# A change to a kernel

A Trainium2 kernel in raw Bass. Each change is traced through the code before it is run; then its result is given, and at the end why.

## The inputs

The reference program's inputs, by name, type and shape:

~~~text
L0_attn_inp: float32 [4, 2048, 512]
L0_attn_W_in: float32 [512, 2048]
L0_attn_conv_w: float32 [4, 1, 1024]
L0_attn_conv_b: float32 [1024]
L0_attn_W_x: float32 [1024, 32]
L0_attn_W_dt: float32 [1024, 1024]
L0_attn_b_dt: float32 [1024]
L0_attn_W_out: float32 [1024, 512]
L0_attn_A: float32 [1024, 16]
L0_attn_D: float32 [1024]
L0_ffn_W_r: float32 [512, 512]
L0_ffn_W_k: float32 [512, 512]
L0_ffn_W_v: float32 [512, 512]
L0_ffn_mu_r: float32 [512]
L0_ffn_mu_k: float32 [512]
~~~

## The kernel

This version passes the check below. Parts that the changes do not touch are left out, as marked.

~~~python
from contextlib import ExitStack
import concourse.bass as bass
from concourse import mybir
F32 = mybir.dt.float32
F32R = mybir.dt.float32r
ALU = mybir.AluOpType
ACT = mybir.ActivationFunctionType
P = 128
BATCH, SEQ, DM = 4, 2048, 512
DI, DS, KC = 1024, 16, 4
EPS = 1e-5
NB = DM // P
ND = DI // P
PAD_L, PAD_R = 1, 2
FT = 512
FJ = FT // P
# ... lines 17 to 23 left out
MC = SEQ // T
SG = 2
SD = 1
NG = DS // SG
NU = NG * ND
# ... lines 29 to 37 left out
def ffn_phase(nc, name, x_in, w_r, w_k, w_v, mu_r, mu_k, out, ahead, hT_pad=None):
# ... lines 39 to 41 left out
    with ExitStack() as ctx:
# ... lines 43 to 50 left out
        half = sb("half", [P, FJ])
# ... lines 52 to 143 left out
        def _(sp):
# ... lines 145 to 165 left out
            def body(b, c, i, left):
                if mixer and left == 2:
                    sp.wait_ge(s_xr, BATCH * FC)
                    sp.wait_ge(s_out, 16 * i)
                    for half in range(2):
                        columns = slice(half * DI, (half + 1) * DI)
# ... lines 172 to 194 left out
        def _(pool):
            nc.gpsimd.memset(ident[:, :], 0.0).then_inc(s_id, 1)
            nc.gpsimd.memset(half[:, :], -0.5).then_inc(s_id, 1)
# ... lines 198 to 203 left out
            def power(which, k):
                pool.wait_ge(s_ve, k + 1)
                nc.gpsimd.tensor_tensor(rstd[:, which], ve[:, which], half[:, :], ALU.pow).then_inc(s_rs, 1)
# ... lines 207 to 331 left out
        def _(dve):
# ... lines 333 to 358 left out
            def mixed(i, slot, n, lo, hi, done, low):
# ... lines 360 to 365 left out
                elif not (isinstance(i, int) and i == 0):
# ... lines 367 to 381 left out
            def centre(half):
                for c in range(2 * half, 2 * half + 2):
# ... lines 384 to 454 left out
        def _(pe):
            M = nc.tensor
            def turn_weights(nth, of=range(NB)):
                for g, n, c in groups(nth, of):
# ... lines 459 to 462 left out
                    elif nth == 1:
# ... lines 464 to 475 left out
            def turn1(i):
                def bank(f):
                    if f >= 2:
                        pe.wait_ge(s_tc, NB * i + f - 1)
                    elif isinstance(i, int) and i < 2:
                        pe.wait_ge(s_wc, (2 * i + 1) * NB - 1 + f)
                    elif mixer and not (isinstance(i, int) and i < 3):
# ... lines 483 to 486 left out
            def turn2(i, blocks=range(NB)):
                def bank(f):
                    if f >= 2:
                        pe.wait_ge(s_t2c, NB * i + f - 1)
                    elif isinstance(i, int) and i >= BATCH * FC - 2:
# ... lines 492 to 545 left out
            def w_in_means(half):
                for c in range(2 * half, 2 * half + 2):
                    if half:
# ... lines 549 to 576 left out
def mixer_phase(nc, hT_pad, xs_in, ahead, w_dt, w_out, w_k, mu_r, mu_k, bc_dram, w_in_dram, out):
# ... lines 578 to 581 left out
    LAST = BATCH * MC - 1
    with ExitStack() as ctx:
# ... lines 584 to 588 left out
        w_in_sb, w_x_sb = ahead.w_in, ahead.w_x
        cs = ahead.w_in.rearrange("p f (h s t) -> p (f h) s t", s=SG, t=T)
        w_u = sb("w_u", [P, NB, P])
        w_z = sb("w_z", [P, NB, P])
        w_d = sb("w_d", [P, ND, P])
        w_o = sb("w_o", [P, NW, DM])
        cw, cb, bdt, d_sb, a_sb = ahead.cw, ahead.cb, ahead.bdt, ahead.d, ahead.a
        hst = sb("hst", [P, ND, DS])
        hT = [ahead.hT0, sb("hT1", [P, NB, TH])]
        u = sb("u", [P, 2, ND, T])
        en = sb("en", [P, T])
        dl = sb("dl", [P, NL, T])
        du = sb("du", [P, 2, T])
        gy = sb("gy", [P, 2, ND, T])
        bs = sb("bs", [P, NG, SG, T])
        dbu = sb("dbu", [P, NM, SG, T])
        hc = sb("hc", [P, NC, SD, T])
        hx = sb("hx", [P, NX2, SD, T])
        hp = sb("hp", [P, NH, SG - SD, T])
        xo = sb("xo", [P, 2, DM])
        yt = sb("yt", [P, T])
        bc = yt[0:2 * DS, :]
        xl = hT[(LAST - 1) % 2]
        w_last = u[:, (LAST - 1) % 2]
        ps_y = [ctx.enter_context(nc.psum_tensor(f"mx_ps_y{n}", [P, 512], F32)) for n in range(2)]
        ps_c = ctx.enter_context(nc.psum_tensor("mx_ps_c", [P, 512], F32))
        ps_da = [ctx.enter_context(nc.psum_tensor(f"mx_ps_da{n}", [P, SD, T], F32)) for n in range(NA)]
        ps_m = [ctx.enter_context(nc.psum_tensor(f"mx_ps_m{n}", [P, 512], F32)) for n in range(NP)]
        s_id = sem("ident_made")
        s_wv = ahead.s_wv
        s_ws = sem("w_in_stored")
        s_wu = sem("w_in_slice_loaded")
        s_wz = sem("w_gate_slice_loaded")
        s_wd = sem("w_dt_slice_loaded")
        s_wo = [sem(f"w_out_slice_loaded{n}") for n in range(NW)]
        s_wl = sem("last_w_out_loaded")
        s_ht = [ahead.s_h0, sem("hT_loaded1")]
        s_pi = sem("input_in_psum")
        s_pz = sem("gate_in_psum")
        s_pb = sem("bc_in_psum")
        s_pd = sem("dt_in_psum")
        s_pq = sem("out_part_summed")
        s_po = sem("last_out_summed")
        s_c0 = sem("conv_tap0")
        s_cv = sem("conv_steps")
        s_cq = sem("conv_ready")
        s_u = sem("u_ready")
        s_bc = sem("bc_copied")
        s_bcd = sem("bc_stored")
        s_bl = [sem(f"b_loaded{n}") for n in range(NG // 2)]
        s_cl = [sem(f"c_loaded{n}") for n in range(NG // 2)]
        s_abs = sem("dt_abs")
        s_rl = sem("dt_relu")
        s_en = sem("dt_exp")
        s_sp = sem("dt_log")
        s_dl = sem("delta_ready")
        s_du = sem("du_ready")
        s_m1 = sem("dbu_ready")
        s_da = sem("da_ready")
        s_sc = sem("scanned")
        s_kd = sem("psum_state_kept")
        s_st = sem("sbuf_state_kept")
        s_m2 = sem("psum_states_times_c")
        s_m2x = sem("second_psum_states_times_c")
        s_rcx = sem("second_psum_states_summed")
        s_kdx = sem("second_psum_state_kept")
        s_pr = sem("sbuf_states_times_c")
        s_rc = sem("psum_states_summed")
        s_r = sem("sbuf_states_summed")
        s_zc = sem("z_copied")
        s_zs = sem("z_silu")
        s_yt = sem("y_token_major_copied")
        s_yd = sem("skip_in_psum")
        s_yb = sem("y_turned_back")
        s_g = sem("gated")
        s_x = sem("xs_loaded")
        s_xl = sem("last_xs_loaded")
        s_bz = sem("bc_cleared")
        s_ri = sem("residual_in_psum")
        s_o = sem("out_ready")
# ... lines 669 to 714 stand in the diff
            return sum(m < n for m in ALL_IN_PSUM)
        def step_to(n):
            k = 1
            while n - k in ALL_IN_PSUM:
                k += 1
            return k
        def last_in_sbuf(n):
            while n % NU in ALL_IN_PSUM:
                n -= 1
            return n
        def is0(i):
            return isinstance(i, int) and i == 0
        def due(units, n, i, lag=0):
            shifts = [s for s in (2, 1, 0, -1) if not isinstance(i, int) or 0 <= i + s <= LAST]
            return [(b, s) for s in shifts for b, at in enumerate(units) if at + lag == n - NU * s]
        def due_before(units, n, lag=0):
            return [(b, c) for c in (1, 0) for b, at in enumerate(units) if at + lag + NU * c == n]
        def due_after(units, n, lag=0):
            return [b for b, at in enumerate(units) if at + lag == NU + n]
        def y_sum(b):
            return ps_y[b % 2]
        def last_bank(j):
            return (ps_m[0], ps_m[1], ps_c, ps_y[0])[j]
        def in_bank(c, q):
            return ps_m[q % 2 if is0(c) else 0]
        def over_chunks(eng, prologue, body, epilogue=None):
            if prologue:
                prologue()
            for c in range(MC):
                body(c, c % 2, c == 0)
            with eng.Fori(1, BATCH - 1) as b:
                for c in range(MC):
                    body(MC * b + c, c % 2, c == 0)
            for c in range(MC):
                body(MC * (BATCH - 1) + c, c % 2, c == 0)
            if epilogue:
                epilogue()
        @block.sync
        def _(sp):
            def load_hT(b, c, par):
                sp.dma_start(hT[par][:, :, :], hT_pad[:, :, bass.ds(ROW * b + T * c, TH)]).then_inc(s_ht[par], 16)
            def spread(g, dst, done, first):
                rows = bc_dram[first + SG * g:first + SG * (g + 1), :].rearrange("s t -> (s t)")
                sp.dma_start(dst[:, g].rearrange("p s t -> p (s t)"),
                             rows.unsqueeze(0).to_broadcast([P, SG * T])).then_inc(done[g // 2], 16)
            def store_bc(i):
                sp.wait_ge(s_bc, 16 * (i + 1))
                sp.dma_start(bc_dram[:, :], bc[:, :]).then_inc(s_bcd, 16)
            def load_tile(i, j):
                sp.dma_start(xo[:, j % 2, :], xs_v[i][:, j, :]).then_inc(s_x, 16)
            def store_tile(i, j):
                sp.wait_ge(s_o, TJ * i + (j + 1))
                sp.dma_start(out_v[i][:, j, :], xo[:, j % 2, :]).then_inc(s_out, 16)
                if j < 2:
                    sp.wait_ge(s_out, 16 * (TJ * i + (j + 1)))
                    load_tile(i, j + 2)
                elif not (isinstance(i, int) and i == LAST - 1):
                    sp.wait_ge(s_out, 16 * (TJ * i + (j + 1)))
                    load_tile(i + 1, j - 2)
            def chunk(i, par, b_next, c_next):
                if not is0(i):
                    for j in range(TJ - 1):
                        store_tile(i - 1, j)
                sp.wait_ge(s_pz, ND * (i + 1))
                if not (isinstance(i, int) and i + 2 > LAST):
                    load_hT(b_next, c_next, par)
                else:
                    sp.dma_start(xl[:, :, 0:DM], xs_v[LAST]).then_inc(s_xl, 16)
                if not is0(i):
                    store_tile(i - 1, TJ - 1)
                store_bc(i + 1)
                sp.wait_ge(s_bcd, 16 * (i + 2))
                for g in range(NG):
                    sp.wait_ge(s_m1, NU * i + NU - NG + g + 1)
                    spread(g, bs, s_bl, 0)
                for g in range(NG):
                    sp.wait_ge(s_m2, NU * i + NU - NG + g + 1)
                    sp.wait_ge(s_pr, NU * i + NU - NG + g + 1)
                    spread(g, cs, s_cl, DS)
            load_hT(0, 1, 1)
# ... lines 795 to 803 left out
            sp.wait_ge(s_pi, NI)
            sp.wait_ge(s_ws, 16 * NB)
            for g in range(NG):
# ... lines 807 to 820 left out
            store_tile(LAST - 1, 0)
            sp.wait_ge(s_yb, ND * LAST)
            sp.wait_ge(s_du, ND * LAST)
            sp.dma_start(w_last[:, :, :], w_out_v).then_inc(s_wl, 16)
            for j in range(1, TJ):
                store_tile(LAST - 1, j)
# ... lines 827 to 829 left out
            sp.wait_ge(s_m2, NU * LAST + NU - NG + 4)
            sp.wait_ge(s_pr, NU * LAST + NU - NG + 4)
            sp.dma_start(ahead.tokens(0), out.rearrange("b (c j p) d -> (b c) p j d", c=FC, p=P)[0]).then_inc(ahead.s_x0, 16)
            sp.dma_start(ahead.tokens(1), w_k.rearrange("(o p) c -> p o c", p=P)).then_inc(ahead.s_wk, 16)
            for j in range(TJ):
                sp.wait_ge(s_o, TJ * LAST + (j + 1))
                sp.dma_start(out_v[LAST][:, j, :], xl[:, j, 0:DM]).then_inc(s_out, 16)
        @block.gpsimd
        def _(pool):
# ... lines 839 to 847 left out
            def times_b(i, n, k):
                b, g = divmod(n, NG)
# ... lines 850 to 853 left out
                if not (is0(i) and n < NM):
# ... lines 855 to 861 left out
            def times_c_sbuf(c, n):
                b, g = divmod(n, NG)
# ... lines 864 to 873 left out
            def prologue():
                for n in range(EARLIEST, 0):
                    for b, c in due_before(ADD_AT, n):
                        add_log(c, b)
                    for b, c in due_before(DU_AT, n):
                        delta_u(c, c, b)
            def body(i, par, first):
                for n in range(NU):
                    if is0(i) and n < 2:
                        times_b(i, n, 1)
                    elif n % 2 == 0:
                        times_b(i, n, 2)
                    for bb, s in due(DU_AT, n, i):
                        delta_u(i + s, (par + s) % 2, bb)
                    for m, s in due(TIMES_AT, n, i):
                        times_c(i + s, TIMES[m])
                    for bb, s in due(ADD_AT, n, i):
                        add_log(i + s, bb)
            def epilogue():
                for n in range(NU):
                    for m in due_after(TIMES_AT, n):
                        times_c(LAST, TIMES[m])
            over_chunks(pool, prologue, body, epilogue)
        @block.scalar
        def _(act):
            A = nc.scalar
            def load_w_u(c, b):
                if b == 0 and isinstance(c, int) and c == 1:
                    act.wait_ge(s_ws, 16 * NB)
                act.wait_ge(s_pi, NI * c + 2 * b)
                A.dma_start(w_u[:, :, :], w_in_dram[b]).then_inc(s_wu, 16)
            def load_w_z(c, b):
                if is0(c) and b == 0:
# ... lines 907 to 910 left out
            def load_w_d(c, b):
                if not (is0(c) and b == 0):
                    act.wait_ge(s_pd, ND * c + b)
                A.dma_start(w_d[:, :, :], w_dt_v[:, :, b * P:(b + 1) * P]).then_inc(s_wd, 16)
            def load_w_o(c, m):
                if isinstance(c, int) and c == LAST:
                    return
                if not (is0(c) and m < NW):
                    act.wait_ge(s_pq, TJ * ND * c + (m - NW + 1))
                A.dma_start(w_o[:, m % NW, :], w_out_v[:, m % ND, :]).then_inc(s_wo[m % NW], 16)
            def first_tap(c, cp, q):
                b, h = divmod(q, 2)
                act.wait_ge(s_pi, NI * c + (q + 1))
                if not (isinstance(c, int) and c < 2):
                    act.wait_ge(s_du, ND * (c - 2) + (b + 1))
                A.activation(u[:, cp, b, h * TI:(h + 1) * TI], in_bank(c, q)[:, 0:TI], ACT.Identity, bias=cb[:, b:b + 1],
                             scale=cw[:, 0, b:b + 1]).then_inc(s_c0, 1)
            def silu_u(c, cp, k):
                q = u[:, cp, SB * k:SB * (k + 1), :]
                act.wait_ge(s_cq, NI * c + 2 * SB * (k + 1))
                A.activation(q, q, ACT.Silu).then_inc(s_u, SB)
            def copy_y(c, b):
                act.wait_ge(s_r, NU * c + NG * (b + 1))
                if not (is0(c) and b == 0):
                    act.wait_ge(s_yb, ND * c + b)
                if b == 6 and not (isinstance(c, int) and c == LAST):
# ... lines 937 to 967 left out
            def copy_bc(c):
                act.wait_ge(s_pb, c + 1)
                if not is0(c):
                    act.wait_ge(s_yb, ND * (c - 1) + 6)
                    act.wait_ge(s_bcd, 16 * c)
                A.activation(bc[:, :], ps_c[0:2 * DS, :], ACT.Copy).then_inc(s_bc, 16)
            def relu(c, b):
                act.wait_ge(s_pd, ND * c + (b + 1))
                if not (is0(c) and b == 0):
                    act.wait_ge(s_dl, ND * c + b)
                A.activation(en[:, :], ps_m[1][:, :], ACT.Abs, bias=bdt[:, b:b + 1]).then_inc(s_abs, 1)
                A.activation(dl[:, b % NL, :], ps_m[1][:, :], ACT.Relu, bias=bdt[:, b:b + 1]).then_inc(s_rl, 1)
            def exp_neg(c, b):
                act.wait_ge(s_abs, ND * c + (b + 1))
                A.activation(en[:, :], en[:, :], ACT.Exp, scale=-1.0).then_inc(s_en, 1)
            def log(c, b):
                act.wait_ge(s_en, ND * c + (b + 1))
                A.activation(en[:, :], en[:, :], ACT.Ln, bias=1.0).then_inc(s_sp, 1)
            def keep(c, n):
                if in_psum(2 * n + 1):
                    return
                b, g = divmod(n, NG)
                act.wait_ge(s_sc, 2 * (NU * c + n + 1))
                A.activation(hst[:, b, SG * g + SD:SG * (g + 1)], hp[:, n % NH, :, T - 1], ACT.Copy).then_inc(s_st, step_to(n))
            def before(p):
                return max(q for q in range(p - 2 * NU, p) if DA_BANK[q % (2 * NU)] == DA_BANK[p])
            def bank_scanned(i, p):
                if not is0(i) or before(p) >= 0:
                    act.wait_ge(s_sc, 2 * NU * i + (before(p) + 1))
            def keep_psum(i, p):
                m = before(p)
                if is0(i) and m < 0:
                    return
                n = m // 2
                b, g = divmod(n % NU, NG)
                if m % 2 == 0:
                    act.wait_ge(s_m2, NU * i + (n + 1))
                    A.activation(hst[:, b, SG * g:SG * g + SD], ps_da[DA_BANK[p]][:, :, T - 1], ACT.Copy).then_inc(s_kd, 1)
                    act.wait_ge(s_kd, NU * i + (n + 1))
                else:
                    act.wait_ge(s_m2x, NE * i + extra(n) + 1)
                    A.activation(hst[:, b, SG * g + SD:SG * (g + 1)], ps_da[DA_BANK[p]][:, :, T - 1], ACT.Copy).then_inc(s_kdx, 1)
                    act.wait_ge(s_kdx, NE * i + extra(n) + 1)
            def decay(i, p):
                if in_psum(before(p)):
                    keep_psum(i, p)
                else:
                    bank_scanned(i, p)
                n, half = divmod(p, 2)
                b, g = divmod(n, NG)
                for k in range(SD):
                    s = SG * g + SD * half + k
                    ins = A.activation(ps_da[DA_BANK[p]][:, k, :], dl[:, b % NL, :], ACT.Exp, scale=a_sb[:, b, s:s + 1])
                ins.then_inc(s_da, 1)
            def prologue():
                load_w_d(0, 0)
                act.wait_ge(s_wv, 16 * 6)
                A.preload_act_table_set("silu_and_others")
                for n in range(EARLIEST, 0):
                    for b, c in due_before(IN_AT, n, TAPS):
                        first_tap(c, c, b)
                    if n == RELU_AT[0]:
                        A.preload_act_table_set("natural_log_exp_and_others")
                    for b, c in due_before(RELU_AT, n):
                        relu(c, b)
                        exp_neg(c, b)
                    for b, c in due_before(LOG_AT, n):
                        log(c, b)
                    for b, c in due_before(GATE_AT, n, ZCOPY):
                        copy_z(c, c, b)
                    for b, c in due_before(CLEAR_AT, n):
                        clear_bc(c)
                    for b, c in due_before(BC_COPY_AT, n):
                        copy_bc(c)
                    for b, c in due_before(WU_AT, n):
                        if c == 1:
                            load_w_u(c, b)
                    for b, c in due_before(WZ_AT, n):
                        load_w_z(c, b)
                    for b, c in due_before(WD_AT, n):
                        if b > 0:
# ... lines 1049 to 1077 stand in the diff
                        clear_bc(i + s)
                    for bb, s in due(BC_COPY_AT, n, i):
                        copy_bc(i + s)
                    for j, s in due(EVAC_AT, n, i):
                        copy_out(i + s, j)
                    for j, s in due(RES_AT, n, i):
                        if not (isinstance(i, int) and i + s == LAST):
                            residual(i + s, j)
                    for bb, s in due(RELU_AT, n, i):
                        exp_neg(i + s, bb)
                    for bb, s in due(LOG_AT, n, i):
                        log(i + s, bb)
                    for bb, s in due(WU_AT, n, i):
                        load_w_u(i + s, bb)
                    for bb, s in due(WZ_AT, n, i):
                        load_w_z(i + s, bb)
                    for bb, s in due(WD_AT, n, i):
# ... lines 1095 to 1111 stand in the diff
            over_chunks(act, prologue, body, epilogue)
        @block.vector
        def _(dve):
            V = nc.vector
            def conv(c, cp, q, step):
                b, h = divmod(q, 2)
                x = u[:, cp, b, h * TI:(h + 1) * TI]
                if step == 1:
                    dve.wait_ge(s_c0, NI * c + (q + 1))
                else:
                    dve.wait_ge(s_cv, (KC - 2) * NI * c + ((KC - 2) * q + step - 1))
                V.scalar_tensor_tensor(out=x, in0=in_bank(c, q)[:, step:step + TI], scalar=cw[:, step, b:b + 1],
                                       in1=x, op0=ALU.mult, op1=ALU.add).then_inc(s_cq if step == KC - 1 else s_cv, 1)
            def gated(c, cp, b):
                q = gy[:, cp, b, :]
                dve.wait_ge(s_zs, ND * c + (b + 1))
                dve.wait_ge(s_yb, ND * c + (b + 1))
                V.tensor_tensor(q, y_sum(b)[:, :], q, ALU.mult).then_inc(s_g, 1)
            def last_residual(j):
                dve.wait_ge(s_po, j + 1)
                dve.wait_ge(s_xl, 16)
                V.tensor_tensor(xl[:, j, 0:DM], last_bank(j)[:, :], xl[:, j, 0:DM], ALU.add).then_inc(s_o, 1)
            def scan(i, n, half, first):
                b, g = divmod(n, NG)
                p = 2 * n + half
                s = half
                dve.wait_ge(s_da, 2 * NU * i + (p + 1))
                da = ps_da[DA_BANK[p]][:, 0, :]
                V.tensor_tensor_scan(da if in_psum(p) else hp[:, n % NH, 0, :], da, dbu[:, n % NM, s, :],
                                     0.0 if first else hst[:, b, SG * g + s:SG * g + s + 1],
                                     ALU.mult, ALU.add).then_inc(s_sc, 1)
            def times_c(i, n):
                b, g = divmod(n, NG)
                dve.wait_ge(s_sc, 2 * NU * i + (2 * n + 1))
                if b == 0:
                    dve.wait_ge(s_cl[g // 2], 32 * (i + 1))
                if not (is0(i) and n < NC):
                    dve.wait_ge(s_rc, NU * i + (n - NC + 1))
                V.tensor_tensor(hc[:, n % NC, :, :], ps_da[DA_BANK[2 * n]][:, :, :], cs[:, g, 0:SD, :],
                                ALU.mult).then_inc(s_m2, 1)
            def times_c_second(i, n):
                g, e = n % NG, extra(n)
                dve.wait_ge(s_sc, 2 * NU * i + (2 * n + 2))
                if not (is0(i) and e < NX2):
                    dve.wait_ge(s_rcx, NE * i + (e - NX2 + 1))
                V.tensor_tensor(hx[:, e % NX2, :, :], ps_da[DA_BANK[2 * n + 1]][:, :, :], cs[:, g, SD:SG, :],
                                ALU.mult).then_inc(s_m2x, 1)
            def prologue():
                dve.wait_ge(s_wv, 16 * 6)
                for n in range(EARLIEST, 0):
                    for q, c in due_before(IN_AT, n, TAPS):
                        for step in range(1, KC):
                            conv(c, c, q, step)
            def finish(i, par, n):
                for b, s in due(YG_AT, n, i):
                    gated(i + s, (par + s) % 2, b)
            def taps(i, par, n, step):
                for q, s in due(IN_AT, n, i, TAPS):
                    conv(i + s, (par + s) % 2, q, step)
            def body(i, par, first):
                for n in range(NU):
                    if not first:
                        dve.wait_ge(s_st, NU * i + last_in_sbuf(n - NU) + 1)
                        if n == 0:
                            dve.wait_ge(s_kd, NU * i - 2)
                        if n == NU - 2:
                            dve.wait_ge(s_kd, NU * i)
                        if n in ALL_IN_PSUM[:1]:
                            dve.wait_ge(s_kdx, NE * i)
                    dve.wait_ge(s_m1, NU * i + (n + 1))
                    if not (is0(i) and n < NH):
                        dve.wait_ge(s_r, NU * i + last_in_sbuf(n - NH) + 1)
                    scan(i, n, 0, first)
# ... lines 1185 to 1195 stand in the diff
            def epilogue():
                for n in range(NU):
                    for b in due_after(YG_AT, n):
                        gated(LAST, LAST % 2, b)
                for j in range(TJ):
                    last_residual(j)
            over_chunks(dve, prologue, body, epilogue)
        @block.tensor
        def _(pe):
            M = nc.tensor
            def input_product(c, cp, q):
                b, h = divmod(q, 2)
                if is0(c):
                    if q >= 2:
                        pe.wait_ge(s_cq, q - 1)
                else:
                    pe.wait_ge(s_cq, NI * c + q)
                    if h == 0:
                        pe.wait_ge(s_wu, 16 * (ND * (c - 1) + b + 1))
                if q == 0:
                    pe.wait_ge(s_ht[cp], 8 * (c - cp) + 16)
                for f in range(NB):
                    w = w_in_sb[:, f, b * P:(b + 1) * P] if is0(c) else w_u[:, f, :]
                    ins = M.matmul(in_bank(c, q)[:, 0:TIH], w, hT[cp][:, f, h * TI:h * TI + TIH],
                                   start=(f == 0), stop=(f == NB - 1))
                ins.then_inc(s_pi, 1)
            def gate_product(c, cp, b):
                if is0(c) and b == 0:
                    pe.wait_ge(s_cq, NI)
                else:
                    pe.wait_ge(s_rl, ND * c + b)
                pe.wait_ge(s_wz, 16 * (ND * c + b + 1))
                for f in range(NB):
                    ins = M.matmul(ps_m[1][:, :], w_z[:, f, :], hT[cp][:, f, PAD_L:PAD_L + T],
                                   start=(f == 0), stop=(f == NB - 1))
                ins.then_inc(s_pz, 1)
            def bc_product(c, cp, part):
                ks = BC_K[part]
                if part == 0:
                    pe.wait_ge(s_bz, c + 1)
                pe.wait_ge(s_u, ND * c + (ks[-1] + 1))
                for k in ks:
                    ins = M.matmul(ps_c[0:2 * DS, :], w_x_sb[:, k, :], u[:, cp, k, :],
                                   start=False, stop=(k == ND - 1), skip_group_check=True)
                if ks[-1] == ND - 1:
                    ins.then_inc(s_pb, 1)
            def dt_product(c, cp, b, part):
                ks = DT_K[part]
                if part == 0:
                    pe.wait_ge(s_zc, ND * c + (b + 1))
                    pe.wait_ge(s_wd, 16 * (ND * c + b + 1))
                pe.wait_ge(s_u, ND * c + (ks[-1] + 1))
                for k in ks:
                    ins = M.matmul(ps_m[1][:, :], w_d[:, k, :], u[:, cp, k, :],
                                   start=(k == 0), stop=(k == ND - 1), skip_group_check=True)
                if ks[-1] == ND - 1:
                    ins.then_inc(s_pd, 1)
            def out_product(c, cp, m):
                j, b = divmod(m, ND)
                if b == 0:
                    pe.wait_ge(s_ri, TJ * c + (j + 1))
                if j == 0:
                    pe.wait_ge(s_g, ND * c + (b + 1))
                pe.wait_ge(s_wo[m % NW], 16 * (TJ * ND // NW * c + m // NW + 1))
                M.matmul(ps_c[:, :], gy[:, cp, b, j * P:(j + 1) * P], w_o[:, m % NW, :],
                         start=False, stop=(b == ND - 1), skip_group_check=True).then_inc(s_pq, 1)
            def last_out_product(j, b0, b1):
                if b0 == 0:
                    if j == 0:
                        pe.wait_ge(s_wl, 16)
                    elif j == 1:
                        pe.wait_ge(s_rl, ND * (LAST + 1))
                    elif j == 2:
                        pe.wait_ge(s_o, TJ * LAST)
                    else:
                        pe.wait_ge(s_g, ND * LAST + ND - 1)
                pe.wait_ge(s_g, ND * LAST + b1)
                for b in range(b0, b1):
                    ins = M.matmul(last_bank(j)[:, :], gy[:, LAST % 2, b, j * P:(j + 1) * P], w_last[:, b, :],
                                   start=(b == 0), stop=(b == ND - 1), skip_group_check=True)
                if b1 == ND:
                    ins.then_inc(s_po, 1)
            def turn_onto(b, pair, first):
                for k in range(SD):
                    for j in range(TJ):
                        ins = M.matmul(y_sum(b)[:, j * P:(j + 1) * P], pair[:, k, j * P:(j + 1) * P], ident[:, :],
                                       is_transpose=True, start=(first and k == 0 and j == 0), stop=False,
                                       skip_group_check=True)
                return ins
            def sum_psum_states(c, n):
                b, g = divmod(n, NG)
                if g == 0 and not (is0(c) and b < 2):
                    pe.wait_ge(s_g, ND * c + (b - 1))
                pe.wait_ge(s_m2, NU * c + (n + 1))
                turn_onto(b, hc[:, n % NC], g == 0).then_inc(s_rc, 1)
            def sum_states(c, n):
                b = n // NG
                if n in ALL_IN_PSUM:
                    e = extra(n)
                    pe.wait_ge(s_m2x, NE * c + e + 1)
                    turn_onto(b, hx[:, e % NX2], False).then_inc(s_rcx, 1)
                else:
                    pe.wait_ge(s_pr, NU * c + (n + 1))
                    turn_onto(b, hp[:, n % NH], False).then_inc(s_r, step_to(n))
            def turn_back(c, b):
                pe.wait_ge(s_yd, ND * c + (b + 1))
                for j in range(TJ):
                    ins = M.matmul(y_sum(b)[:, j * P:(j + 1) * P], yt[:, j * P:(j + 1) * P], ident[:, :],
                                   is_transpose=True, start=False, stop=(j == TJ - 1), skip_group_check=True)
                ins.then_inc(s_yb, 1)
            def prologue():
                for n in range(EARLIEST, 0):
                    for m, c in due_before(DT_AT, n):
                        dt_product(c, c, m // 3, m % 3)
                    for m, c in due_before(BC_AT, n):
                        pe.wait_ge(s_wv, 16 * 6)
                        bc_product(c, c, m)
                    for b, c in due_before(GATE_AT, n):
                        gate_product(c, c, b)
                    for q, c in due_before(IN_AT, n):
                        input_product(c, c, q)
                pe.wait_ge(s_id, 2)
            def body(i, par, first):
                for n in range(NU):
# ... lines 1320 to 1325 stand in the diff
                        out_product(i + s, (par + s) % 2, m)
                    for m, s in due(BC_AT, n, i):
                        bc_product(i + s, (par + s) % 2, m)
                    for m, s in due(DT_AT, n, i):
# ... lines 1330 to 1337 stand in the diff
                        sum_states(i - 1, NU + n - SUM_LAG)
                    if n >= SUMC_LAG:
                        sum_psum_states(i, n - SUMC_LAG)
                    elif not is0(i):
                        sum_psum_states(i - 1, NU + n - SUMC_LAG)
                    for b, s in due(BACK_AT, n, i):
                        turn_back(i + s, b)
            def epilogue():
                for n in range(BACK_AT[-1] + 1 - NU):
                    if n < SUM_LAG:
                        sum_states(LAST, NU + n - SUM_LAG)
                    if n < SUMC_LAG:
                        sum_psum_states(LAST, NU + n - SUMC_LAG)
                    for b in due_after(BACK_AT, n):
                        turn_back(LAST, b)
                    if n == 1:
                        for j in range(TJ - 1):
                            last_out_product(j, 6, 7)
                    if n == 2:
                        last_out_product(TJ - 1, 0, 3)
                    if n == 4:
                        last_out_product(TJ - 1, 3, 7)
                for j in range(TJ):
                    last_out_product(j, ND - 1, ND)
            over_chunks(pe, prologue, body, epilogue)
class Ahead:
    def __init__(self, nc, ctx, w_in, conv_w, conv_b, w_x, b_dt, d_vec, a_mat):
        def sb(n, shape):
            return ctx.enter_context(nc.sbuf_tensor(f"mx_{n}", shape, F32))
        def sem(n):
            return ctx.enter_context(nc.semaphore(f"mx_{n}"))
        self.w_in = sb("w_in", [P, NB, 2 * DI])
        self.w_in_dram = w_in
        self.hT0 = sb("hT0", [P, NB, TH])
        self.w_x = sb("w_x", [P, ND, 2 * DS])
        self.cw = sb("cw", [P, KC, ND])
        self.cb = sb("cb", [P, ND])
        self.bdt = sb("bdt", [P, ND])
        self.d = sb("d", [P, ND])
        self.a = sb("a", [P, ND, DS])
        self.vectors = (
            (self.cw[:, :, :], conv_w.rearrange("k o (f p) -> p (k o) f", p=P)),
            (self.cb[:, :], conv_b.rearrange("(f p) -> p f", p=P)),
            (self.bdt[:, :], b_dt.rearrange("(f p) -> p f", p=P)),
            (self.d[:, :], d_vec.rearrange("(f p) -> p f", p=P)),
            (self.a[:, :, :], a_mat.rearrange("(f p) n -> p f n", p=P)),
            (self.w_x[:, :, :], w_x.rearrange("(f p) n -> p f n", p=P)),
        )
        self.s_wv = sem("vectors_loaded")
        self.s_out = sem("xs_stored")
        self.s_ht = sem("hT_stored")
        self.s_h0 = sem("hT_loaded0")
        self.mu = self.cw[:, 0, :].rearrange("p (n f) -> p n f", n=2)
        self.s_mu = sem("mu_loaded")
        self.s_x2 = sem("x2_stored")
        self.s_x0 = sem("first_x_loaded")
        self.s_wk = sem("k_weight_loaded")
    def tokens(self, n):
        return self.w_in[:, n, :].rearrange("p (j d) -> p j d", j=FJ)
    def channels(self, n):
        return self.w_in[:, n, :].rearrange("p (f t) -> p f t", f=NB)
def program(nc, inp, w_in, conv_w, conv_b, w_x, w_dt, b_dt, w_out, a_mat, d_vec, w_r, w_k, w_v, mu_r, mu_k, out):
    xs = nc.dram_tensor("xs_scratch", (BATCH, SEQ, DM), F32).ap()
    x2 = nc.dram_tensor("x2_scratch", (BATCH, SEQ, DM), F32).ap()
    hT_pad = nc.dram_tensor("hT_scratch", (P, NB, BATCH * ROW), F32).ap()
    bc_dram = nc.dram_tensor("bc_scratch", (2 * DS, T), F32).ap()
    w_in_dram = nc.dram_tensor("w_in_scratch", (2 * ND, P, NB, P), F32).ap()
    with ExitStack() as ctx:
        ahead = Ahead(nc, ctx, w_in, conv_w, conv_b, w_x, b_dt, d_vec, a_mat)
        ffn_phase(nc, "f1", inp, w_r, w_k, w_v, mu_r, mu_k, xs, ahead, hT_pad)
        mixer_phase(nc, hT_pad, xs, ahead, w_dt, w_out, w_k, mu_r, mu_k, bc_dram, w_in_dram, x2)
        ffn_phase(nc, "f2", x2, w_r, w_k, w_v, mu_r, mu_k, out, ahead)
_INS = ["L0_attn_inp", "L0_attn_W_in", "L0_attn_conv_w", "L0_attn_conv_b", "L0_attn_W_x", "L0_attn_W_dt",
        "L0_attn_b_dt", "L0_attn_W_out", "L0_attn_A", "L0_attn_D", "L0_ffn_W_r", "L0_ffn_W_k", "L0_ffn_W_v",
        "L0_ffn_mu_r", "L0_ffn_mu_k"]
def kernel(**inputs):
    import numpy as np
    import concourse.bacc as bacc
    from concourse.bass_utils import run_bass_kernel_spmd
    nc = bacc.Bacc("TRN2", target_bir_lowering=False, num_devices=1, dynamic_dma_scratch_size=1024)
# ... lines 1418 to 1426 left out
~~~

## The check

Each version is built for the chip and then run in the instruction-level simulator with its race detector on. The run must end, and the outputs must be finite and agree with the reference within bounds. A version can fail by a data race, a semaphore race, a deadlock, NaN or inf, wrong values, a read of memory that it has not written, or a refusal by the build. The simulator fills memory that was never written with NaN and refuses most reads of bytes that still belong to an earlier tile.

## Change 1, to the kernel above

~~~diff
--- before.py
+++ after.py
@@ -669,46 +669,50 @@
         s_out = ahead.s_x2
         block = ctx.enter_context(nc.Block())
         NI = 2 * ND
-        IN_AT = [NG // 2 * q - NU - 13 for q in range(NI)]
-        GATE_AT = [NG * b - 12 for b in range(ND)]
-        DT_AT = [NG * b + d for b in range(ND) for d in (-10, -9, -8)]
-        DT_K = (range(0, 4), range(4, 5), range(5, 8))
-        BC_AT = [-15, -14, -13, -11]
-        BC_K = (range(0, 3), range(3, 5), range(5, 6), range(6, 8))
-        CLEAR_AT, BC_COPY_AT = [-16], [-9]
-        RELU_AT = [NG * b - 6 for b in range(ND)]
-        LOG_AT = [NG * b - 5 for b in range(ND)]
-        ADD_AT = [NG * b - 3 for b in range(ND)]
-        DU_AT = [NG * b - 2 for b in range(ND)]
+        IN_AT = [NG * b - NU + d for b in range(ND) for d in (-18, -15)]
+        GATE_AT = [NG * b - 11 for b in range(ND)]
+        DT_AT = [NG * b + d for b in range(ND) for d in (-9, -8, -7)]
+        DT_K = (range(0, 4), range(4, 6), range(6, 8))
+        BC_AT = [-14, -13, -12]
+        BC_K = (range(0, 3), range(3, 6), range(6, 8))
+        CLEAR_AT, BC_COPY_AT = [-15], [-9]
+        RELU_AT = [NG * b - 5 for b in range(ND)]
+        LOG_AT = [NG * b - 4 for b in range(ND)]
+        ADD_AT = [NG * b - 2 for b in range(ND)]
+        DU_AT = [NG * b - 1 for b in range(ND)]
         SB = ND // 4
         U_SILU_AT = [SB * NG * k - NU + 1 for k in range(ND // SB)]
         Z_SILU_AT = [SB * NG * k + 1 for k in range(ND // SB)]
         YT_AT = [NG * b + NG + 5 for b in range(ND)]
-        BACK_AT = [NG * b + NG + 5 for b in range(ND)]
-        YG_AT = [NG * b + NG + 6 for b in range(ND)]
-        OUT_AT = [NU + n for n in (-6, -5, -3, -3, 1, 1, 2, 9,
-                                   13, 13, 17, 17, 18, 19, 21, 21,
-                                   25, 25, 26, 27, 29, 29, 33, 33,
-                                   37, 37, 41, 41, 42, 43, 45, 45)]
+        BACK_AT = [NG * b + NG + 6 for b in range(ND)]
+        YG_AT = [NG * b + NG + 8 for b in range(ND)]
+        OUT_AT = [NU + n for n in (-6, -6, -5, -5, -4, -2, 2, 10,
+                                   14, 16, 18, 18, 19, 19, 20, 22,
+                                   26, 26, 27, 27, 28, 30, 32, 34,
+                                   38, 40, 42, 42, 43, 43, 44, 46)]
         RES_AT = [NU - 7] + [OUT_AT[ND * j - 1] + 2 for j in range(1, TJ)]
         EVAC_AT = [OUT_AT[ND * (j + 1) - 1] + 2 for j in range(TJ)]
-        WU_AT = [NG * b - 80 for b in range(ND)]
-        WZ_AT = [NG * b - 18 for b in range(ND)]
-        WD_AT = [NG * b - 14 for b in range(ND)]
+        WU_AT = [NG * b - 85 for b in range(ND)]
+        WZ_AT = [NG * b - 17 for b in range(ND)]
+        WD_AT = [NG * b - 13 for b in range(ND)]
         WO_AT = [n - NU + 1 for n in OUT_AT[-NW:]] + [n + 1 for n in OUT_AT[:-NW]]
         LAST_OUT_AT = {52: ((0, 0, 2),), 53: ((0, 2, 4),), 54: ((0, 4, 5), (1, 0, 1)), 55: ((1, 1, 3),),
                        56: ((1, 3, 5),), 57: ((2, 0, 2),), 58: ((2, 2, 4),), 59: ((2, 4, 5), (0, 5, 6)),
                        60: ((1, 5, 6), (2, 5, 6))}
         TAPS, ZCOPY = 1, 1
-        KEEP_LAG, SUMC_LAG, SUM_LAG = 1, 3, 4
+        SUMC_LAG, SUM_LAG = 3, 4
         TIMES = list(range(0, NU, 2))
         TIMES_AT = [n + 4 for n in TIMES]
         EARLIEST = WU_AT[0]
         DA_BANK = [p % NA for p in range(2 * NU)]
         ALL_IN_PSUM = (4, 5, 12, 13, 20, 21, 28, 29, 36, 37, 44, 45, 52, 53)
         NE = len(ALL_IN_PSUM)
-        def before_visit(n):
-            return any(n % NU == (at + 1) % NU for at in Z_SILU_AT)
+        def visit_in(n):
+            return n in Z_SILU_AT
+        def around_visit(p):
+            return any(2 * at + 2 <= p <= 2 * at + 6 for at in Z_SILU_AT)
+        def behind_visit(n):
+            return any(n == at + 2 for at in Z_SILU_AT)
         def in_psum(p):
             return p % 2 == 0 or p % (2 * NU) // 2 in ALL_IN_PSUM
         def extra(n):
@@ -1049,29 +1053,29 @@
                             load_w_d(c, b)
                     for k, c in due_before(U_SILU_AT, n):
                         silu_u(c, c, k)
+            def first_taps(i, par, n):
+                for q, s in due(IN_AT, n, i, TAPS):
+                    first_tap(i + s, (par + s) % 2, q)
             def body(i, par, first):
                 for n in range(NU):
                     b, g = divmod(n, NG)
                     if g == 0:
                         act.wait_ge(s_dl, ND * i + b + 1)
                     for half in range(2):
-                        if before_visit(n) and half == 0:
-                            continue
-                        decay(i, 2 * n + half)
-                        if half == 0 or before_visit(n):
+                        if not around_visit(2 * n + half):
+                            decay(i, 2 * n + half)
+                        if half == 0:
                             for bb, s in due(RELU_AT, n, i):
                                 relu(i + s, bb)
-                            for q, s in due(IN_AT, n, i, TAPS):
-                                first_tap(i + s, (par + s) % 2, q)
+                            if not visit_in(n - 1):
+                                first_taps(i, par, n)
                             for bb, s in due(YT_AT, n, i):
                                 copy_y(i + s, bb)
                                 skip(i + s, (par + s) % 2, bb)
-                    if n >= KEEP_LAG:
-                        keep(i, n - KEEP_LAG)
-                    elif not is0(i):
-                        keep(i - 1, NU + n - KEEP_LAG)
-                    if before_visit(n + 1):
-                        decay(i, 2 * n + 2)
+                    if n == 0 and not is0(i):
+                        keep(i - 1, NU - 1)
+                    elif n > 0 and not visit_in(n - 1):
+                        keep(i, n - 1)
                     for bb, s in due(GATE_AT, n, i, ZCOPY):
                         copy_z(i + s, (par + s) % 2, bb)
                     for bb, s in due(CLEAR_AT, n, i):
@@ -1095,17 +1099,24 @@
                         load_w_d(i + s, bb)
                     for m, s in due(WO_AT, n, i):
                         load_w_o(i + s, m)
-                    if due(Z_SILU_AT, n, i):
+                    if visit_in(n):
+                        decay(i, 2 * n + 2)
+                        keep(i, n)
+                        decay(i, 2 * n + 4)
+                        decay(i, 2 * n + 3)
+                        first_taps(i, par, n + 1)
                         A.preload_act_table_set("silu_and_others")
                         for k, s in due(Z_SILU_AT, n, i):
                             silu_z(i + s, (par + s) % 2, k)
                         for k, s in due(U_SILU_AT, n, i):
                             silu_u(i + s, (par + s) % 2, k)
                         A.preload_act_table_set("natural_log_exp_and_others")
+                        decay(i, 2 * n + 5)
+                        decay(i, 2 * n + 6)
             def epilogue():
                 for n in range(NU):
-                    if n < KEEP_LAG:
-                        keep(LAST, NU + n - KEEP_LAG)
+                    if n == 0:
+                        keep(LAST, NU - 1)
                     for b in due_after(YT_AT, n):
                         copy_y(LAST, b)
                         skip(LAST, LAST % 2, b)
@@ -1185,11 +1196,11 @@
                     if n - 1 in ALL_IN_PSUM:
                         times_c_second(i, n - 1)
                     taps(i, par, n, 1)
-                    if before_visit(n):
+                    if behind_visit(n):
                         times_c(i, n)
                     scan(i, n, 1, first)
                     taps(i, par, n, 2)
-                    if not before_visit(n):
+                    if not behind_visit(n):
                         times_c(i, n)
                     finish(i, par, n)
                     taps(i, par, n, 3)
@@ -1320,6 +1331,8 @@
                     if isinstance(i, int) and i == LAST:
                         for j, b0, b1 in LAST_OUT_AT.get(n, ()):
                             last_out_product(j, b0, b1)
+                    for q, s in due(IN_AT, n, i):
+                        input_product(i + s, (par + s) % 2, q)
                     for m, s in due(OUT_AT, n, i):
                         if isinstance(i, int) and i + s == LAST:
                             continue
@@ -1330,8 +1343,6 @@
                         dt_product(i + s, (par + s) % 2, m // 3, m % 3)
                     for b, s in due(GATE_AT, n, i):
                         gate_product(i + s, (par + s) % 2, b)
-                    for q, s in due(IN_AT, n, i):
-                        input_product(i + s, (par + s) % 2, q)
                     if n >= SUM_LAG:
                         sum_states(i, n - SUM_LAG)
                     elif not is0(i):
~~~

### Trace

**Step 1. The diff in order.**
- Schedule tables: IN_AT, GATE_AT, DT_AT/DT_K, BC_AT/BC_K (four parts become three), CLEAR_AT, RELU_AT, LOG_AT, ADD_AT, DU_AT, BACK_AT, YG_AT, OUT_AT, WU_AT, WZ_AT and WD_AT move. They touch ps_m, ps_c, ps_y, w_u, w_z, w_d, dl and du.
- KEEP_LAG goes. `before_visit` becomes `visit_in`, `around_visit` and `behind_visit`.
- Scalar body: decays 2n+2 to 2n+6 are issued around the table switch in the order 2n+2, 2n+4, 2n+3, visit, 2n+5, 2n+6. `keep` and `first_taps` move with them (ps_da, hst, s_da, s_st, s_c0).
- Scalar epilogue: the last keep is rewritten.
- Vector body: `times_c` runs before the second scan at `behind_visit` instead of `before_visit`.
- Tensor body: `input_product` moves to the front of the unit.

**Step 2. Constants.** DS=16 and SG=2 give NG=8; ND=8, NU=64. `yt` has TJ=4 blocks of 128, so T=512, MC=4, LAST=15. ps_da tiles fill a bank each. With 2 ps_y, 1 ps_c and at least 2 ps_m among 8 banks, NA is at most 3; 3 is used below. Z_SILU_AT is 1, 17, 33, 49.

**Step 3. Are the input stages still in order?** For q=2b the product is at 8b-82 and taps at 8b-81; for q=2b+1, at 8b-79 and 8b-78. The second product needs `s_cq` from the first one's taps, three units earlier. WU at 8b-85 waits `NI * c + 2 * b`, met by the product at 8b-87. EARLIEST=-85 lies above -128, so shift 2 covers it, and the prologue takes what falls below 0. hT for chunk i+2 loads after `s_pz >= ND*(i+1)`, met by the gate at unit 45; the first product is at 46. This may stall but makes no circle.

**Step 4. Gate, dt and bc.** Modulo 8: gate 5, copy_z 6, dt 7, 0, 1, relu 3, log 4, add 6, du 7. Each follows its producer. The gate waits `s_rl` from unit 3, and WD at residue 3 waits `s_pd` from residue 1. For bc, ps_c is cleared at 49, after the last out product (46) and its evacuation (48). Products at 50, 51, 52 need `s_u` up to 8, from the visit at 49. The parts 0-2, 3-5, 6-7 cover all k, and so do 0-3, 4-5, 6-7. Closed as far as the printed lines reach; `clear_bc` is left out.

**Step 5. The y path.** turn_back(b) is at 8b+14 and gated(b) at 8b+16. The next user of that ps_y bank is at 8(b+2)+3 and waits `s_g >= ND*c + (b+2) - 1`, which gated(b) meets. Out products for b=5, 6, 7 at 62, 66, 74 follow gating at 56, 64, 72. Closed by `pe.wait_ge(s_g, ...)`.

**Step 6. Does the decay set stay complete?** For visit 1, `around_visit` excludes p=4 to 8 from the loop. The visit issues 4, 6, 5, 7, 8, each once. The other visits take 36-40, 68-72 and 100-104. Keep: unit 0 keeps the previous 63, n=1 keeps 0, the visit keeps 1, n=2 skips, n=3 keeps 2. Complete.

**Step 7. Do bank reuse and deadlock close?** decay(4): before=1, wait s_sc 2. decay(6): before=3, not in PSUM, wait s_sc 4. decay(5): before=2, wait s_m2 2, met by times_c(1). decay(7): before=4, wait s_m2 3, met by times_c(2) after scan p=5. decay(8): wait s_sc 6. The s_kd keeps still run in order (m=2, then 4). times_c(3) needs only scan p=6. No circle.

**Step 8. Does s_da still name the right decay?** The reader is unchanged: `dve.wait_ge(s_da, 2 * NU * i + (p + 1))`. With offset 2*NU*i removed, the count is 5 after decay(4), 6 after decay(6) and 7 after decay(5). Scan p=4 waits 5: right. Scan p=5 waits 6, which decay(6) meets, while it reads `ps_da[DA_BANK[5]]`, bank slot 2, written by decay(5). Scan p=6 waits 7: right. So scan p=5 needs another order.

**Step 9. Can taps supply that order?** The Vector body at n=2 runs scan p=4, then `taps(i, par, n, 1)`, then scan p=5. Step 1 of conv waits `s_c0 >= NI*c + q + 1`, raised by `first_tap`. `first_taps(i, par, n + 1)` is issued after decay(5) on the Scalar queue. The Trainium skill's PSUM page calls that queue strict FIFO and says an engine-attached update fires on completion. With completions in queue order, this wait covers decay(5). It exists only if a tap is due at n=2, 18, 34, 50.

**Step 10. Is a tap always due there?** The odd taps sit at 8b-78: -78, -70, -62, ..., -22.
- n=2: 2-64=-62, so b=2, s=1.
- n=18: -46, b=4, s=1.
- n=34: -30, b=6, s=1.
- n=50: 50-128=-78, b=0, s=2.

`due` keeps a shift only if `0 <= i + s <= LAST` when i is an int. i=0 and the middle chunks inside Fori have them all. The last batch runs i=12 to 15 as ints. At i=14, n=50 needs s=2, giving 16 > 15: no tap. At i=15, n=2, 18, 34 need s=1, giving 16: no tap; n=50 has none either.

**Step 11. Does another wait cover i=14, n=50?** There p=101. Scalar issues decay(100), keep(49), decay(102), then keep_psum for m=98 with its wait and decay(101). Before scan p=101 the Vector queue waits on: s_st for the previous chunk's state, s_m1 from Pool's dbu, s_r for old hp slots, s_da 101 for scan p=100, then s_da 102 (each plus 2*NU*14). times_c(50) comes after this scan, since `behind_visit(50)` is false (51 is the match). `times_c_second` needs n-1=49 in ALL_IN_PSUM, and it is not. No wait follows decay(101). The count 102 arrives with decay(102).

**Step 12. What happens there?** Once decay(102) finishes and scan p=100 is over, scan p=101 may begin while the keep copy or Exp of decay(101) is still working on ps_da[101 % 3 = 2]. Scalar writes and Vector reads one bank in the same partitions with nothing between them. The same PSUM page also lists this as a bank collision. The same gap recurs four times in chunk 15.

**Step 13. Remaining places.** Early decays stay within the same b (p=104 is n=52, b=6), so dl is already final through `s_dl`. The first_tap before the visit waits s_pi from the product one unit earlier; placing that product first on Tensor helps. The s_da increments all come from one queue, so the fault is a count standing for the wrong bank rather than competing incrementers.

**Step 14. Weighing.** The schedule moves close, and no deadlock appears. The 4, 6, 5 swap is covered by the tap wait only while later chunks exist. It opens first at chunk 14, unit 50, on every schedule as a missing order. The forecast is a data race on a ps_da bank between decay(2n+3) and its scan.

Verdict before the run: it fails with a data race (chance of passing: 5 in 100).

### Result

The version failed with a data race.

~~~text
RaceCondition: Single-core race (core 0)
WRITE(mx_u) without proper synchronization with prior op READ(mx_u) which is PE instruction #3477, but this WRITE is only synchronized with PE instructions through #3464.
Prior Instruction I-34661 :  PE Matmult wait:S[mx_u_ready]>=4 out=[dt.float32@mx_ps_m1_set:[[512, 128], [1, 512]]] in=[dt.float32@mx_u_set:[[8192, 128], [1, 512]], dt.float32@mx_w_d_set:[[1024, 128], [1, 128]]] start_tensor_calc=True stop_tensor_calc=False tile_size=(128, 128) tile_position=(0, 0) 
Current Instruction I-10253 : ACT Activation wait:S[mx_du_ready]>=1 out=[dt.float32@mx_u_set:[[8192, 128], [1, 256]]] in=[dt.float32@mx_ps_m0_set:[[512, 128], [1, 256]], dt.float32@mx_cb_set:[[8, 128], [1, 1]], dt.float32@mx_cw_set:[[32, 128], [1, 1]], 0] func=ActivationFunctionType.Identity  update:S[mx_conv_tap0]++1
~~~

## Trying a fix

The ACT write waits `s_du` >= 1: `first_tap(2, 0, 0)`, at unit 47 of chunk 0. The PE read waits `s_u` >= 4: part 0 of `dt_product(0, 0, 7, 0)`, also unit 47, reading the same u block. `IN_AT` now puts the new product at 46, ahead of dt, so `s_pi` stops at #3464. Twelve transposes (`sum_states`, `sum_psum_states`, `turn_back`) follow; #3477 is dt's first matmul. Formerly the product came at 51, after dt at 46 to 48.

The tap needs dt part 0 counted. Waiting `s_pd` would deadlock: the q=1 product precedes dt part 2 in unit 49 and needs this tap. A new semaphore on part 0 avoids that; later taps follow products behind it. Steps 8 to 12's separate miscount of `s_da` is mended too.

~~~diff
--- before.py
+++ after.py
@@ -628,4 +628,5 @@
         s_pb = sem("bc_in_psum")
         s_pd = sem("dt_in_psum")
+        s_dk = sem("dt_first_part_summed")
         s_pq = sem("out_part_summed")
         s_po = sem("last_out_summed")
@@ -928,4 +929,6 @@
                 if not (isinstance(c, int) and c < 2):
                     act.wait_ge(s_du, ND * (c - 2) + (b + 1))
+                    if q == 0:
+                        act.wait_ge(s_dk, ND * (c - 1))
                 A.activation(u[:, cp, b, h * TI:(h + 1) * TI], in_bank(c, q)[:, 0:TI], ACT.Identity, bias=cb[:, b:b + 1],
                              scale=cw[:, 0, b:b + 1]).then_inc(s_c0, 1)
@@ -1147,5 +1150,6 @@
                 p = 2 * n + half
                 s = half
-                dve.wait_ge(s_da, 2 * NU * i + (p + 1))
+                late = 1 if half == 1 and visit_in(n - 1) else 0
+                dve.wait_ge(s_da, 2 * NU * i + (p + 1 + late))
                 da = ps_da[DA_BANK[p]][:, 0, :]
                 V.tensor_tensor_scan(da if in_psum(p) else hp[:, n % NH, 0, :], da, dbu[:, n % NM, s, :],
@@ -1262,4 +1266,6 @@
                 if ks[-1] == ND - 1:
                     ins.then_inc(s_pd, 1)
+                if part == 0:
+                    ins.then_inc(s_dk, 1)
             def out_product(c, cp, m):
                 j, b = divmod(m, ND)
~~~

`s_dk` reaches ND*(c-1) only after all eight first parts of chunk c-2, so the tap follows the last read of u block 0. That part needs `copy_z` from unit 46, earlier on the Scalar queue, so no circle forms. Scan 2n+3 now waits for decay(2n+3), the third of its group, which needs only earlier scans. The risks are one more semaphore and a further missing order in the left-out lines; passing looks likely. Chance of passing: 77 in 100.

The patched version passed the check.

The run confirms that `s_dk` closes the reported race; the patched version was not run on a chip. The `scan` hunk was not tested alone, so the run does not prove its need. The forecast's "needs only earlier scans" is false: `decay(2n+3)` also waits `s_m2`, which `times_c` raises. The patch cures the fault. The q=0 tap, with the Scalar work behind it, now waits for all of dt part 0, of which only the k=0 matmul reads u block 0.

## Why change 1 failed

The rule comes from the message and the code: a write must be ordered after an earlier read of the same bytes. Before the change, `s_pi` gave that order, because the product whose count the tap waits on followed the dt reads on the same queue. The Trainium skill says engines are unsynchronised except through semaphores, so a chip could feed overwritten `u` to the matmul.

The trace in hindsight. The forecast outcome was right, but not for the reported cause: steps 8 to 12 decided it with `ps_da`, while the message names `mx_u`.

Step 14, "The schedule moves close", is false, because the first input product now precedes a dt read of the block that its tap overwrites. Its "opens first at chunk 14, unit 50" holds for the `ps_da` gap alone; the reported race comes in chunk 0, so the forecast named the wrong buffer and place. Step 3 checked `s_pi`, w_u and hT, but never who still reads `u`. Its "three units earlier" is also false for the taps: they stand at 8b-81, two units before the second product at 8b-79; only the first product is three units earlier. This does not change the outcome. Step 4 placed dt against its producers, but not against the tap that overwrites the `u` it reads. Step 7's "times_c(3) needs only scan p=6" is false as written: `times_c` also waits on `s_cl` when `b == 0`, and on `s_rc` except for the first `NC` units of chunk 0. The patched version ran to its end with these waits in place.

The `s_da` gap recounts correctly from the code, given the unprinted NA=3 that step 2 guessed and steps 7 and 11 use. No run shows it. The patched version keeps the order of the decays and closes the gap with the higher count in `scan`.

To carry over. When a schedule table moves a producer earlier in a pipeline that reuses its buffers, list every engine that still reads the slot it will overwrite. For each engine, the writer's own included, check that the writer waits, directly or through a chain of waits, on a semaphore raised by the last such read or by an instruction that completes after it; for reads on the writer's own engine an explicit drain serves too.
